# A change to a kernel

A Trainium2 kernel in Tile for eight cores. Each change is traced through the code before it is run; then its result is given, and at the end why.

## The kernel

This version passes the check below.

~~~python
import numpy as np
import concourse.bass as bass
from concourse import mybir
f32 = mybir.dt.float32
bf16 = mybir.dt.bfloat16
u32 = mybir.dt.uint32
Act = mybir.ActivationFunctionType
Alu = mybir.AluOpType
AX = mybir.AxisListType
NB, T, D = 8, 37, 192
NT = NB * T
GRP = [(0, 3), (3, 3), (6, 2)]
CAP = int(1.25 * 64 * T * 2 / 8)
NREL = 2 * T - 1
def input_shard_spec():
    return {"x": (("core_a", "core_b", "hbm"), None, None, None)}
def _consts():
    import ml_dtypes
    n37 = np.arange(111) % T
    cb = np.zeros((128, 128 + 4 * 111 + NREL), np.float32)
    cb[:, :128] = np.eye(128)
    o = 128
    cb[n37, o + np.arange(111)] = 1.0
    cb[37, o:o + 111] = (n37 == 0)
    cb[38, o:o + 111] = (n37 != 0)
    o += 111
    cb[40, o:o + 111] = (n37 != 0)
    o += 111
    cb[39, o:o + 111] = 1.0
    o += 111
    cb[41, o:o + 111] = 1.0
    o += 111
    pos = np.arange(-T + 1, T, dtype=np.float32)
    pr = np.exp(np.log(T + 1) / 16).astype(np.float32)
    cw = pr ** np.arange(1, 17, dtype=np.float32) - np.float32(1.0)
    emb = (cw[None] > np.abs(pos)[:, None]).astype(np.float32)
    pe = np.concatenate([emb, np.sign(pos)[:, None] * emb], -1)
    cb[:32, o:o + NREL] = pe.T
    dl = np.zeros((8, 8), np.float32)
    for p in range(8):
        dl[p, :p] = 2.0 ** -25
        dl[p, p] = -4.0
    return cb.astype(ml_dtypes.bfloat16), dl
def kernel(tc, ins, outs):
    nc = tc.nc
    out = outs[0]
    x = ins["x"]
    cb_np, dl_np = _consts()
    cb_d = nc.inline_tensor(cb_np, name="cb_const")
    dl_d = nc.inline_tensor(dl_np, name="dl_const")
    RP = 8 * NREL
    rd = nc.dram_tensor("rel_scratch", [4, 128, RP], bf16)
    nc.scalar.preload_act_table_set("natural_log_exp_and_others")
    from contextlib import ExitStack
    with ExitStack() as es:
        cp = es.enter_context(tc.sbuf_pool(name="cp", bufs=1))
        wk = es.enter_context(tc.sbuf_pool(name="wk", bufs=2))
        sm = es.enter_context(tc.sbuf_pool(name="sm", bufs=3))
        pp_cm = tc.psum_pool(name="pp", bufs=8)
        pp = pp_cm.__enter__()
        pa_cm = tc.sbuf_pool(name="pa", bufs=1)
        pa = pa_cm.__enter__()
        def persist(shape, dt, name):
            return cp.tile(shape, dt, name=name)
        def mmt(shape, name, dt=f32):
            return pp.tile(shape, dt, name=name, tag="mm", bufs=8)
        XN = [pa.tile([48, 1536], bf16, name=f"xn{c}") for c in range(3)]
        XW = [pa.tile([48, 6, 256], bf16, name=f"xw{c}") for c in range(3)]
        Wf = pa.tile([128, 2, 3, D], bf16, name="wlin")
        Gl = persist([128, 2, 3], bf16, "ln1g")
        Bl = persist([128, 2, 3], bf16, "ln1b")
        cb = persist([128, 128 + 4 * 111 + NREL], bf16, "cb")
        ROWS = persist([42, D], bf16, "rows")
        Wq = persist([96, 2, 512], bf16, "wq")
        Wk = persist([96, 2, 512], bf16, "wk_")
        Wv = persist([96, 2, 768], bf16, "wv")
        Wo = persist([96, 8, D], bf16, "wo")
        Wrk = persist([32, 512], bf16, "wrk")
        rb = persist([128, 2, 4], bf16, "rb")
        Wg = persist([96, 2, 8], bf16, "wg")
        b2 = persist([8, D], bf16, "b2")
        delta = persist([128, 8], f32, "delta")
        W1 = persist([97, 8, 2, 768], bf16, "w1")
        W2 = [persist([128, 2, 3, 2, D], bf16, f"w2_{e}") for e in range(4)]
        def xload(c, eng):
            base = x[0:1]
            eng.dma_start(out=XN[c][:], in_=bass.AP(base.tensor, base.offset + c * 9216, [[27648, NB], [1536, 6], [1, 1536]]))
        xload(0, nc.sync)
        nc.scalar.dma_start(out=cb[:], in_=cb_d[:, :])
        xload(1, nc.sync)
        nc.scalar.dma_start(out=Wf[:].rearrange("p h c n -> p h (c n)"), in_=ins["L0_tok_W_lin"][:, :].rearrange("(h p c) n -> p h (c n)", h=2, c=3))
        nc.gpsimd.dma_start(out=Gl[:], in_=ins["L0_tok_ln1_g"][:].rearrange("(h p c) -> p h c", h=2, c=3))
        nc.gpsimd.dma_start(out=Bl[:], in_=ins["L0_tok_ln1_b"][:].rearrange("(h p c) -> p h c", h=2, c=3))
        xload(2, nc.sync)
        nc.scalar.dma_start(out=ROWS[0:37], in_=ins["L0_tok_pos_embedding"][0, 0:T])
        nc.scalar.dma_start(out=Wrk[:], in_=ins["L0_attn_Wrk"][:, :])
        nc.sync.dma_start(out=Wq[:], in_=ins["L0_attn_Wq"][:].rearrange("(k p) n -> p k n", p=96))
        nc.gpsimd.dma_start(out=ROWS[37:38], in_=ins["L0_tok_cls_token"][0])
        for i, key in ((38, "L0_tok_ln2_b"), (39, "L0_attn_bo"), (40, "L0_tok_ln2_g"), (41, "L0_tok_b_lin")):
            nc.gpsimd.dma_start(out=ROWS[i:i + 1], in_=ins[key][:].unsqueeze(0))
        nc.sync.dma_start(out=Wk[:], in_=ins["L0_attn_Wk"][:].rearrange("(k p) n -> p k n", p=96))
        nc.sync.dma_start(out=Wv[:], in_=ins["L0_attn_Wv"][:].rearrange("(k p) n -> p k n", p=96))
        nc.sync.dma_start(out=Wo[:], in_=ins["L0_attn_Wo"][:].rearrange("(h p) n -> p h n", p=96))
        nc.gpsimd.dma_start(out=rb[:, 0], in_=ins["L0_attn_r_w_bias"][:].rearrange("(a c) k -> (c k) a", c=2))
        nc.gpsimd.dma_start(out=rb[:, 1], in_=ins["L0_attn_r_r_bias"][:].rearrange("(a c) k -> (c k) a", c=2))
        nc.gpsimd.dma_start(out=Wg[:], in_=ins["L0_ffn_Wg"][:].rearrange("(k p) n -> p k n", p=96))
        nc.gpsimd.dma_start(out=b2[:], in_=ins["L0_ffn_b2"][:, :])
        pid = nc.gpsimd.partition_id()
        nc.gpsimd.dma_start(out=delta[:], in_=dl_d[bass.ds(pid, 1), :].broadcast_to([128, 8]))
        for e in range(4):
            nc.gpsimd.dma_start(out=W1[0:96, 2 * e:2 * e + 2].rearrange("p e k n -> p (e k) n"), in_=ins["L0_ffn_W1"][2 * e:2 * e + 2].rearrange("e (k p) n -> p (e k) n", p=96))
        nc.gpsimd.dma_start(out=W1[96:97, :, 0], in_=ins["L0_ffn_b1"][:, :].unsqueeze(0))
        identb = cb[:, 0:128]
        sel = [cb[0:42, 128 + 111 * i:128 + 111 * (i + 1)] for i in range(4)]
        peb = cb[0:32, 128 + 444:128 + 444 + NREL]
        ones = persist([128, 128], bf16, "ones")
        nc.vector.memset(ones[:], 1.0)
        epst = persist([128, 1], f32, "epst")
        nc.vector.memset(epst[:], 1e-5)
        XT = pa.tile([128, 6, NB, T], bf16, name="xtok")
        X2 = pa.tile([128, 6, NB, T], bf16, name="xsq")
        hnT = [persist([96, 2, nb, 64], bf16, f"hnT{g}") for g, (b0, nb) in enumerate(GRP)]
        Q2 = [persist([128, 4, nb, 64], bf16, f"q2{g}") for g, (b0, nb) in enumerate(GRP)]
        KZ = [persist([128, 4, nb, 2, T], bf16, f"kz{g}") for g, (b0, nb) in enumerate(GRP)]
        rkZ = persist([128, 4, 2, NREL], bf16, "rkz")
        RK = [persist([128, 8, T], bf16, f"rk{j}") for j in range(4)]
        PP = [persist([128, 8, 64], bf16, f"pp{j}") for j in range(4)]
        PL = persist([128, 3, 9], f32, "pl")
        xT = persist([97, 2, NT], bf16, "xT")
        GW = pa.tile([128, 6, D + 1], bf16, name="gw")
        nc.vector.memset(XT[:, :, :, 0:1], 0.0)
        nc.vector.memset(X2[:, :, :, 0:1], 0.0)
        pwarm = mmt([128, 128], "warm")
        for i in range(24):
            nc.tensor.matmul(pwarm[:], lhsT=ones[:], rhs=ones[:], start=True, stop=True)
        nc.vector.memset(GW[:, :, D:D + 1], 1.0)
        nc.vector.memset(rkZ[:], 0.0)
        for g in range(3):
            nc.vector.memset(hnT[g][:, :, :, T:64], 0.0)
            nc.vector.memset(Q2[g][:, :, :, T:64], 0.0)
        for g in range(3):
            nc.vector.memset(KZ[g][0:64, :, :, 1, :], 0.0)
            nc.vector.memset(KZ[g][64:128, :, :, 0, :], 0.0)
        for j in range(4):
            nc.gpsimd.memset(RK[j][32:64], 0.0)
            nc.gpsimd.memset(RK[j][96:128], 0.0)
            nc.gpsimd.memset(PP[j][:, :, T:64], 0.0)
        nc.gpsimd.memset(PL[:], 0.0)
        nc.gpsimd.memset(xT[96:97], 1.0)
        identf = persist([128, 128], f32, "identf")
        nc.gpsimd.tensor_copy(identf[:], identb)
        rbf = persist([128, 2, 4], f32, "rbf")
        nc.gpsimd.tensor_copy(rbf[:], rb[:])
        dB = persist([128, 4], bf16, "dB")
        nc.gpsimd.tensor_tensor(out=dB[:], in0=rb[:, 0], in1=rb[:, 1], op=Alu.subtract)
        WgF = persist([96, 2, 8], f32, "wgf")
        nc.gpsimd.tensor_copy(WgF[:], Wg[:])
        b2f = persist([8, D], f32, "b2f")
        nc.gpsimd.tensor_copy(b2f[:], b2[:])
        iota = persist([128, NT], f32, "iota")
        nc.gpsimd.iota(iota[:], pattern=[[1, NT]], base=0, channel_multiplier=0, allow_small_or_imprecise_dtypes=True)
        tri = [persist([128, NT], bf16, f"tri{g}") for g in range(3)]
        for g in range(3):
            nc.gpsimd.memset(tri[g][:], 1.0)
            nc.gpsimd.affine_select(out=tri[g][:], in_=tri[g][:], pattern=[[1, NT]], compare_op=Alu.is_gt, fill=0.0, base=-111 * g, channel_multiplier=-1)
        Glf = persist([128, 2, 3], f32, "glf")
        nc.vector.tensor_copy(Glf[:], Gl[:])
        for c in range(3):
            pt = mmt([128, 12, 48], "ps_xt", bf16)
            xw = XW[c][:].rearrange("p w (a q) -> p w a q", q=16)
            xs = XN[c][:].rearrange("p (a w q) -> p w a q", w=6, q=16)
            nc.vector.tensor_copy(xw[:, 0:4], xs[:, 0:4])
            nc.scalar.copy(xw[:, 4:6], xs[:, 4:6])
            for hh in range(2):
                for w in range(6):
                    nc.tensor.transpose(pt[:, hh * 6 + w, :], XW[c][:, w, hh * 128:hh * 128 + 128], identb[:48, :48])
            for hh in range(2):
                dst = XT[:, 2 * c + hh, :, 1:T].rearrange("p b (h w) -> p b h w", w=6)
                src = pt[:, hh * 6:hh * 6 + 6, :].rearrange("p w (b h) -> p b h w", h=6)
                if hh == 0:
                    nc.vector.tensor_copy(dst, src)
                else:
                    nc.scalar.copy(dst, src)
            nc.vector.tensor_tensor(out=X2[:, 2 * c, :, 1:T], in0=XT[:, 2 * c, :, 1:T], in1=XT[:, 2 * c, :, 1:T], op=Alu.mult)
            nc.scalar.activation(X2[:, 2 * c + 1, :, 1:T], XT[:, 2 * c + 1, :, 1:T], Act.Square)
        for c in range(3):
            nc.vector.tensor_scalar(out=GW[:, 2 * c, 0:D], in0=Wf[:, 0, c], scalar1=Glf[:, 0, c:c + 1], scalar2=None, op0=Alu.mult)
            nc.scalar.activation(GW[:, 2 * c + 1, 0:D], Wf[:, 1, c], Act.Copy, scale=Glf[:, 1, c:c + 1])
        def rstd_of(var_ap, n, tag):
            l = sm.tile([128, 1], f32, name=f"ln_{tag}")
            nc.scalar.activation(l[:n], var_ap, Act.Ln, bias=epst[:n])
            yield
            r = sm.tile([128, 1], f32, name=f"rs_{tag}")
            ei = nc.scalar.activation(r[:n], l[:n], Act.Exp, scale=-0.5)
            if tag == "l4":
                e1s.append(ei)
            return r
        def lnstats(src, n, tag):
            st = sm.tile([128, 6], f32, name=f"bs_{tag}")
            nc.vector.bn_stats(out=st[:n], in_=src)
            mv = sm.tile([128, 2], f32, name=f"mv_{tag}")
            yield
            nc.vector.bn_aggr(out=mv[:n], in_=st[:n])
            yield
            r = yield from rstd_of(mv[:n, 1:2], n, tag)
            return mv, r
        h = [persist([111, D], f32, f"h{g}") for g in range(3)]
        hb = [persist([111, D], f32, f"hb{g}") for g in range(3)]
        h2 = [persist([111, D], f32, f"h2{g}") for g in range(3)]
        V = [persist([128, 384], bf16, f"v{b}") for b in range(NB)]
        OT = [persist([96, 8, nb * T], bf16, f"ot{g}") for g, (b0, nb) in enumerate(GRP)]
        RS = [persist([128, 8, NREL], bf16, f"rs{j}") for j in range(4)]
        gate = [persist([111, 8], f32, f"gate{g}") for g in range(3)]
        s_bc = persist([111, D], f32, "s_bc")
        c_bc = persist([111, D], f32, "c_bc")
        PB = persist([111, D], f32, "pb")
        g2 = persist([111, D], f32, "g2")
        bo = persist([111, D], f32, "bo")
        def img(b):
            return (0, b) if b < 3 else (1, b - 3) if b < 6 else (2, b - 6)
        e1s, tanhs = [], []
        def after(a, b):
            tc.add_manual_dep(a.ins, b.ins.name, mybir.DependencyInfo(mybir.DependencyClass.NoSync, mybir.DependencyReason.DATA), reason="order")
        def drive(gens):
            gens = list(gens)
            while gens:
                nxt = []
                for gen in gens:
                    try:
                        next(gen)
                        nxt.append(gen)
                    except StopIteration:
                        pass
                gens = nxt
        def delayed(gen, k):
            for _ in range(k):
                yield
            yield from gen
        def tables():
            ps = mmt([128, 4, NREL], "ps_rk")
            for m in range(4):
                nc.tensor.matmul(ps[:, m], lhsT=Wrk[:, m * 128:(m + 1) * 128], rhs=peb, start=True, stop=True)
            for c in range(2):
                nc.vector.tensor_copy(rkZ[c * 64:c * 64 + 64, :, c, :], ps[c * 64:c * 64 + 64])
        def rows_s():
            ps = mmt([111, D], "ps_s")
            for j in range(6):
                nc.tensor.matmul(ps[:], lhsT=ones[:, 0:111], rhs=GW[:, j, 0:D], start=(j == 0), stop=(j == 5))
            nc.scalar.copy(s_bc[:], ps[:])
            ps = mmt([111, D], "ps_c")
            nc.tensor.matmul(ps[:], lhsT=sel[3], rhs=ROWS[:], start=True, stop=False)
            for j in range(6):
                nc.tensor.matmul(ps[:], lhsT=Bl[:, j % 2, j // 2:j // 2 + 1].broadcast_to([128, 111]), rhs=Wf[:, j % 2, j // 2], start=False, stop=(j == 5))
            nc.scalar.copy(c_bc[:], ps[:])
        def rows_b():
            for i, dst in enumerate((PB, g2, bo)):
                ps = mmt([111, D], "ps_row")
                nc.tensor.matmul(ps[:], lhsT=sel[i], rhs=ROWS[:], start=True, stop=True)
                nc.scalar.copy(dst[:], ps[:])
        def tok(g):
            b0, nb = GRP[g]
            n = nb * T
            ps = mmt([111, D + 4], "ps_tok")
            for j in range(6):
                nc.tensor.matmul(ps[:n, 0:D + 1], lhsT=XT[:, j, b0:b0 + nb].rearrange("p b t -> p (b t)"), rhs=GW[:, j], start=(j == 0), stop=(j == 5))
            for j in range(6):
                nc.tensor.matmul(ps[:n, D + 2:D + 3], lhsT=X2[:, j, b0:b0 + nb].rearrange("p b t -> p (b t)"), rhs=ones[:, 0:1], start=(j == 0), stop=(j == 5))
            if g == 0:
                rows_s()
                rows_b()
            yield
            mu = sm.tile([128, 1], f32, name="mu1")
            nc.vector.tensor_scalar(out=mu[:n], in0=ps[:n, D:D + 1], scalar1=1.0 / 768, scalar2=None, op0=Alu.mult)
            yield
            mq = sm.tile([128, 1], f32, name="mq1")
            nc.vector.tensor_tensor(out=mq[:n], in0=mu[:n], in1=mu[:n], op=Alu.mult)
            yield
            vr = sm.tile([128, 1], f32, name="vr1")
            nc.vector.scalar_tensor_tensor(out=vr[:n], in0=ps[:n, D + 2:D + 3], scalar=1.0 / 768, in1=mq[:n], op0=Alu.mult, op1=Alu.subtract)
            yield
            rs = yield from rstd_of(vr[:n], n, "l1")
            yield
            nm = sm.tile([128, 1], f32, name="nm1")
            nc.vector.scalar_tensor_tensor(out=nm[:n], in0=mu[:n], scalar=-1.0, in1=rs[:n], op0=Alu.mult, op1=Alu.mult)
            yield
            t1 = wk.tile([111, D], f32, name="t1", bufs=3)
            nc.vector.scalar_tensor_tensor(out=t1[:n], in0=s_bc[:n], scalar=nm[:n], in1=c_bc[:n], op0=Alu.mult, op1=Alu.add)
            yield
            y = wk.tile([111, D], f32, name="y", bufs=3)
            nc.vector.scalar_tensor_tensor(out=y[:n], in0=ps[:n, 0:D], scalar=rs[:n], in1=t1[:n], op0=Alu.mult, op1=Alu.add)
            yield
            mv, rs = yield from lnstats(y[:n], n, "l2")
            yn = wk.tile([111, D], f32, name="yn")
            nc.vector.scalar_tensor_tensor(out=yn[:n], in0=y[:n], scalar=mv[:n, 0:1], in1=g2[:n], op0=Alu.subtract, op1=Alu.mult)
            yield
            nc.vector.scalar_tensor_tensor(out=h[g][:n], in0=yn[:n], scalar=rs[:n], in1=PB[:n], op0=Alu.mult, op1=Alu.add)
            nc.gpsimd.tensor_tensor(out=hb[g][:n], in0=h[g][:n], in1=bo[:n], op=Alu.add)
            yield
            mv, rs = yield from lnstats(h[g][:n], n, "l3")
            hn = wk.tile([111, D], bf16, name="hn")
            nc.vector.tensor_scalar(out=hn[:n], in0=h[g][:n], scalar1=mv[:n, 0:1], scalar2=rs[:n], op0=Alu.subtract, op1=Alu.mult)
            yield
            pt = mmt([96, 2, 128], "ps_hT", bf16)
            for k in range(2):
                nc.tensor.transpose(pt[:, k, 0:n], hn[:n, k * 96:(k + 1) * 96], identb[:n, :n])
            nc.scalar.copy(hnT[g][:, :, :, 0:T], pt[:, :, 0:n].rearrange("p k (b t) -> p k b t", t=T))
        def q_(g):
            b0, nb = GRP[g]
            n = nb * T
            ps = mmt([128, 4, n], "ps_q")
            for m in range(4):
                for k in range(2):
                    nc.tensor.matmul(ps[:, m], lhsT=Wq[:, k, m * 128:(m + 1) * 128], rhs=hnT[g][:, k, :, 0:T], start=(k == 0), stop=(k == 1))
            nc.vector.scalar_tensor_tensor(out=Q2[g][:, :, :, 0:T].rearrange("p m b t -> p (m b) t"), in0=ps[:].rearrange("p m (b t) -> p (m b) t", t=T), scalar=0.125, in1=rbf[:, 1, :].unsqueeze(2).broadcast_to([128, 4, n]), op0=Alu.mult, op1=Alu.add)
        def k_(g):
            b0, nb = GRP[g]
            n = nb * T
            ps = mmt([128, 4, n], "ps_k")
            for m in range(4):
                for k in range(2):
                    nc.tensor.matmul(ps[:, m], lhsT=Wk[:, k, m * 128:(m + 1) * 128], rhs=hnT[g][:, k, :, 0:T], start=(k == 0), stop=(k == 1))
            nc.scalar.copy(KZ[g][0:64, :, :, 0, :].rearrange("p m b t -> p (m b) t"), ps[0:64].rearrange("p m (b t) -> p (m b) t", t=T))
            nc.vector.tensor_copy(KZ[g][64:128, :, :, 1, :].rearrange("p m b t -> p (m b) t"), ps[64:128].rearrange("p m (b t) -> p (m b) t", t=T))
        def v_(g):
            b0, nb = GRP[g]
            for b in range(b0, b0 + nb):
                ps = mmt([128, 4, 96], "ps_v")
                for k in range(2):
                    for c in range(2):
                        wv = Wv[:, k, :].rearrange("p (a c v) -> p c a v", c=2, v=96)[:, c]
                        nc.tensor.matmul(ps[64 * c:64 * c + 64], lhsT=hnT[g][:, k, b - b0, :], rhs=wv, start=(k == 0), stop=(k == 1))
                if b % 3 == 2:
                    nc.vector.tensor_copy(V[b][:], ps[:].rearrange("p a v -> p (a v)"))
                else:
                    nc.scalar.copy(V[b][:], ps[:].rearrange("p a v -> p (a v)"))
        def rel(j):
            for u in range(2):
                ps = mmt([128, 2, 2, NREL], "ps_r")
                for i in range(2):
                    g, bi = img(2 * j + i)
                    for mm in range(2):
                        m = u * 2 + mm
                        nc.tensor.matmul(ps[64 * i:64 * i + 64, mm], lhsT=Q2[g][:, m, bi, :], rhs=rkZ[:, m], start=True, stop=True)
                dst = RS[j][:, 4 * u:4 * u + 4, :].rearrange("p h r -> p (h r)")
                srcp = ps[:].rearrange("p a b r -> p (a b r)")
                if u == 0:
                    nc.scalar.copy(dst, srcp)
                else:
                    nc.vector.tensor_copy(dst, srcp)
            nc.sync.dma_start(out=rd[j], in_=RS[j][:].rearrange("p h r -> p (h r)"))
        def rel_back(j):
            for i in range(2):
                base = rd[j]
                sk = bass.AP(base.tensor, base.offset + 64 * i * RP + T - 1, [[RP - 1, T], [NREL, 8], [1, T]])
                last = nc.sync.dma_start(out=RK[j][64 * i:64 * i + T], in_=sk)
            return last
        def attn(j):
            S = mmt([128, 8, T], "S")
            for i in range(2):
                r = slice(64 * i, 64 * i + 64)
                g, bi = img(2 * j + i)
                for m in range(4):
                    o = S[r, 2 * m:2 * m + 2, :]
                    nc.tensor.matmul(o, lhsT=Q2[g][:, m, bi, :], rhs=KZ[g][:, m, bi], start=(m == 0), stop=False, skip_group_check=True)
                    nc.tensor.matmul(o, lhsT=dB[:, m:m + 1].broadcast_to([128, 64]), rhs=KZ[g][:, m, bi], start=False, stop=False, skip_group_check=True)
                nc.tensor.matmul(S[r], lhsT=identb[:, r], rhs=RK[j][:], start=False, stop=True, skip_group_check=True)
            yield
            mx = sm.tile([128, 8], f32, name="mx")
            nc.vector.tensor_reduce(out=mx[:], in_=S[:], axis=AX.X, op=Alu.max)
            yield
            sd = wk.tile([128, 8, T], f32, name="sd")
            nc.vector.tensor_tensor(out=sd[:], in0=S[:], in1=mx[:].unsqueeze(2).broadcast_to([128, 8, T]), op=Alu.subtract)
            ex = wk.tile([128, 8, T], f32, name="ex")
            nc.scalar.activation(ex[:], sd[:], Act.Exp)
            yield
            su = sm.tile([128, 8], f32, name="su")
            nc.vector.tensor_reduce(out=su[:], in_=ex[:], axis=AX.X, op=Alu.add)
            ri = sm.tile([128, 8], f32, name="ri")
            nc.vector.reciprocal(ri[:], su[:])
            nc.gpsimd.tensor_tensor(out=PP[j][:, :, 0:T], in0=ex[:], in1=ri[:].unsqueeze(2).broadcast_to([128, 8, T]), op=Alu.mult)
            yield
            yield
            pt = mmt([128, 4, 128], "ptp", bf16)
            for m in range(4):
                nc.tensor.transpose(pt[:, m], PP[j][:, 2 * m:2 * m + 2, :].rearrange("p a s -> p (a s)"), identb)
            PT = wk.tile([128, 8, T], bf16, name="PT")
            nc.scalar.copy(PT[:], pt[:].rearrange("p m (i t) -> p (m i) t", i=2)[:, :, 0:T])
            yield
            for c in range(2):
                po = mmt([96, 4, 2, T], f"po{c}")
                for m in range(4):
                    for i in range(2):
                        nc.tensor.matmul(po[:, m, i], lhsT=V[2 * j + i][64 * c:64 * c + T, m * 96:(m + 1) * 96], rhs=PT[64 * c:64 * c + T, 2 * m + i, :], start=True, stop=True)
                def evac(dst, src):
                    if c == 0:
                        nc.vector.tensor_copy(dst, src)
                    else:
                        nc.scalar.copy(dst, src)
                if j == 1:
                    for i in range(2):
                        g, bi = img(2 + i)
                        evac(OT[g][:, c::2, bi * T:(bi + 1) * T], po[:, :, i])
                else:
                    g, bi = img(2 * j)
                    evac(OT[g][:, c::2, bi * T:(bi + 2) * T], po[:].rearrange("p m i t -> p m (i t)"))
        def wo(g):
            b0, nb = GRP[g]
            n = nb * T
            tsl = slice(b0 * T, b0 * T + n)
            ps = mmt([111, D], "ps_wo")
            for hh in range(8):
                nc.tensor.matmul(ps[:n], lhsT=OT[g][:, hh, :], rhs=Wo[:, hh], start=(hh == 0), stop=(hh == 7))
            yield
            nc.vector.tensor_tensor(out=h2[g][:n], in0=ps[:n], in1=hb[g][:n], op=Alu.add)
            yield
            mv, rs = yield from lnstats(h2[g][:n], n, "l4")
            xf = wk.tile([111, D], f32, name="xf")
            nc.vector.tensor_scalar(out=xf[:n], in0=h2[g][:n], scalar1=mv[:n, 0:1], scalar2=rs[:n], op0=Alu.subtract, op1=Alu.mult)
            yield
            pt = mmt([96, 2, 128], "ps_xT")
            for k in range(2):
                nc.tensor.transpose(pt[:, k, 0:n], xf[:n, k * 96:(k + 1) * 96], identf[:n, :n])
            xTf = wk.tile([96, 2, 111], f32, name="xTf")
            nc.vector.tensor_copy(xTf[:, :, 0:n], pt[:, :, 0:n])
            nc.scalar.copy(xT[0:96, :, tsl], pt[:, :, 0:n])
            yield
            pg = mmt([111, 8], "ps_g")
            for k in range(2):
                nc.tensor.matmul(pg[:n], lhsT=xTf[:, k, 0:n], rhs=WgF[:, k], start=(k == 0), stop=(k == 1))
            yield
            lg = sm.tile([128, 8], f32, name="lg")
            nc.vector.tensor_copy(lg[:n], pg[:n])
            yield
            m8 = sm.tile([128, 8], f32, name="m8")
            nc.vector.max(out=m8[:n], in_=lg[:n])
            yield
            df = sm.tile([128, 1], f32, name="df")
            nc.vector.tensor_tensor(out=df[:n], in0=m8[:n, 1:2], in1=m8[:n, 0:1], op=Alu.subtract)
            th = sm.tile([128, 1], f32, name="th")
            tanhs.append(nc.scalar.activation(th[:n], df[:n], Act.Tanh, scale=0.5))
            i8 = sm.tile([128, 8], u32, name="i8")
            nc.vector.max_index(out=i8[:n], in_max=m8[:n], in_values=lg[:n])
            yield
            i8f = sm.tile([128, 2], f32, name="i8f")
            nc.vector.tensor_copy(i8f[:n], i8[:n, 0:2])
            yield
            o1 = sm.tile([128, 8], f32, name="o1")
            nc.vector.tensor_scalar(out=o1[:n], in0=iota[:n, 0:8], scalar1=i8f[:n, 0:1], scalar2=None, op0=Alu.is_equal)
            w0 = sm.tile([128, 1], f32, name="w0")
            nc.vector.tensor_scalar(out=w0[:n], in0=th[:n], scalar1=-0.5, scalar2=0.5, op0=Alu.mult, op1=Alu.add)
            o2 = sm.tile([128, 8], f32, name="o2")
            nc.vector.tensor_scalar(out=o2[:n], in0=iota[:n, 0:8], scalar1=i8f[:n, 1:2], scalar2=None, op0=Alu.is_equal)
            yield
            nc.vector.tensor_scalar(out=PL[:n, g, 8:9], in0=w0[:n], scalar1=0.75, scalar2=None, op0=Alu.subtract)
            nc.vector.tensor_tensor(out=PL[:n, g, 0:8], in0=o1[:n], in1=o2[:n], op=Alu.add)
            post.append((g, n, w0, th, o1, o2))
        def gates():
            for g, n, w0, th, o1, o2 in post:
                w1 = sm.tile([128, 1], f32, name="w1")
                nc.gpsimd.tensor_scalar(out=w1[:n], in0=th[:n], scalar1=0.5, scalar2=0.5, op0=Alu.mult, op1=Alu.add)
                gt = sm.tile([128, 8], f32, name="gt")
                nc.gpsimd.tensor_scalar(out=gt[:n], in0=o1[:n], scalar1=w0[:n], scalar2=None, op0=Alu.mult)
                g2t = sm.tile([128, 8], f32, name="g2t")
                nc.gpsimd.tensor_scalar(out=g2t[:n], in0=o2[:n], scalar1=w1[:n], scalar2=None, op0=Alu.mult)
                nc.gpsimd.tensor_tensor(out=gate[g][:n], in0=g2t[:n], in1=gt[:n], op=Alu.add)
        post = []
        drive([delayed(tok(0), 0), delayed(tok(1), 2), delayed(tok(2), 4)])
        pa_cm.__exit__(None, None, None)
        pb = es.enter_context(tc.sbuf_pool(name="pb", bufs=1, reuse_waits="tile"))
        tables()
        q_(0)
        q_(1)
        rel(0)
        k_(0)
        q_(2)
        rel(1)
        rel(2)
        v_(0)
        rel(3)
        for j in range(4):
            last = rel_back(j)
        for e in range(4):
            dw = nc.sync.dma_start(out=W2[e][:].rearrange("p e k r n -> p (e k) (r n)"), in_=ins["L0_ffn_W2"][2 * e:2 * e + 2].rearrange("e (k p r) n -> p (e k) (r n)", p=128, r=2))
            after(dw, last)
        k_(1)
        v_(1)
        k_(2)
        v_(2)
        drive([delayed(attn(j), j) for j in range(4)])
        drive([delayed(wo(g), g) for g in range(3)])
        pp_cm.__exit__(None, None, None)
        G = persist([128, 8, 27], f32, "G")
        grp8 = [list(range(8))]
        with tc.collective(replica_groups=grp8, shared_outs=[G[:]], sems=1) as cc:
            (recv,) = cc.sems
            cc.remote_dma_broadcast_einops(G[:], PL[:].rearrange("p a b -> p (a b)"), remote_sem=recv, repeat="R p f -> S p R f")
            cc.wait_inc(recv, 16, acquire=[G[:]])
        pre = nc.scalar.preload_act_table_set("gelu_and_others")
        for i_ in e1s:
            after(pre, i_)
        for i_ in tanhs:
            after(i_, pre)
        gates()
        pq_cm = tc.psum_pool(name="pq", bufs=1, reuse_waits="tile")
        pq = pq_cm.__enter__()
        Hs = [pb.tile([128, 6, NT], bf16, name=f"hs{e}") for e in range(8)]
        def up(e, c0, c1):
            for q in range(3):
                ph = pq.tile([128, 2, 512], f32, name="ph", tag="ph", bufs=3)
                for r in range(2):
                    cs = slice(q * 256 + r, q * 256 + 256, 2)
                    nc.tensor.matmul(ph[:, r, c0:c1], lhsT=W1[:, e, 0, cs], rhs=xT[:, 0, c0:c1], start=True, stop=False)
                    nc.tensor.matmul(ph[:, r, c0:c1], lhsT=W1[0:96, e, 1, cs], rhs=xT[0:96, 1, c0:c1], start=False, stop=True)
                after(nc.scalar.activation(Hs[e][:, 2 * q:2 * q + 2, c0:c1], ph[:, :, c0:c1], Act.Gelu), pre)
        acc = [persist([111, D], f32, f"acc{g}") for g in range(3)]
        OB = [persist([nb * T, D], bf16, f"ob{g}") for g, (b0, nb) in enumerate(GRP)]
        OUTR = [pb.tile([nb * T, 8, D], bf16, name=f"outr{g}") for g, (b0, nb) in enumerate(GRP)]
        for e in range(3):
            up(e, 0, 222)
        for e in range(3):
            up(e, 222, NT)
        pw = pq.tile([128, NT], f32, name="pw", tag="pr", bufs=1)
        for g, (b0, nb) in enumerate(GRP):
            n = nb * T
            nc.tensor.transpose(pw[:, b0 * T:b0 * T + n], PL[:n, g, 8:9].broadcast_to([n, 128]), identf[:n, :n])
        OW = persist([128, NT], f32, "OW")
        nc.vector.tensor_copy(OW[:], pw[:])
        C = [pb.tile([128, NT], bf16, name=f"C{q}") for q in range(27)]
        Mb = persist([128, 27, 8], bf16, "Mb")
        nc.vector.tensor_copy(Mb[:, 24:27], PL[:, :, 0:8])
        for g in range(3):
            c1 = wk.tile([128, NT], f32, name="c1")
            nc.vector.scalar_tensor_tensor(out=c1[:], in0=OW[:], scalar=PL[:, g, 8:9], in1=tri[g][:], op0=Alu.is_equal, op1=Alu.mult)
            nc.vector.scalar_tensor_tensor(out=C[24 + g][:], in0=OW[:], scalar=PL[:, g, 8:9], in1=c1[:], op0=Alu.is_lt, op1=Alu.add)
        Gv = G[:].rearrange("p r (a b) -> p r a b", b=9)
        nc.vector.tensor_copy(Mb[:, 0:24].rearrange("p (r a) e -> p r a e", a=3), Gv[:, :, :, 0:8])
        Ga = persist([128, 8, 3], f32, "Ga")
        nc.vector.tensor_tensor(out=Ga[:], in0=Gv[:, :, :, 8], in1=delta[:].unsqueeze(2).broadcast_to([128, 8, 3]), op=Alu.add)
        for q in range(24):
            nc.vector.tensor_scalar(out=C[q][:], in0=OW[:], scalar1=Ga[:, q // 3, q % 3:q % 3 + 1], scalar2=None, op0=Alu.is_lt)
        for e in range(3, 7):
            up(e, 0, NT)
        pr = pq.tile([8, NT], f32, name="pr", tag="pr2", bufs=1)
        for i, q in enumerate([24, 25, 26] + list(range(24))):
            nc.tensor.matmul(pr[:], lhsT=Mb[:, q], rhs=C[q][:], start=(i == 0), stop=(i == 26))
        kT = persist([8, NT], f32, "kT")
        nc.vector.tensor_scalar(out=kT[:], in0=pr[:], scalar1=float(CAP), scalar2=None, op0=Alu.is_lt)
        up(7, 0, NT)
        pq_cm.__exit__(None, None, None)
        pz = es.enter_context(tc.psum_pool(name="pz", bufs=8, reuse_waits="tile"))
        def pzt(shape, name):
            return pz.tile(shape, f32, name=name, tag="z", bufs=8)
        of = out[:].rearrange("(r b) t d -> r (b t) d", r=8)
        def keep(g):
            b0, nb = GRP[g]
            n = nb * T
            ts = slice(b0 * T, b0 * T + n)
            pk = pzt([111, 8], "pk")
            nc.tensor.transpose(pk[:n], kT[:, ts], identf[:8, :8])
            nc.vector.tensor_tensor(out=gate[g][:n], in0=gate[g][:n], in1=pk[:n], op=Alu.mult)
            yield
            pk = pzt([8, 128], "pk2")
            nc.tensor.transpose(pk[:, :n], gate[g][:n], identf[:n, :n])
            gT = sm.tile([8, 128], f32, name="gT")
            nc.vector.tensor_copy(gT[:, :n], pk[:, :n])
            yield
            pk = pzt([111, D], "pk3")
            nc.tensor.matmul(pk[:n], lhsT=gT[:, :n], rhs=b2f[:], start=True, stop=True)
            nc.vector.tensor_tensor(out=acc[g][:n], in0=h2[g][:n], in1=pk[:n], op=Alu.add)
        def down(g):
            b0, nb = GRP[g]
            n = nb * T
            ts = slice(b0 * T, b0 * T + n)
            for e in range(8):
                py = pzt([111, D], "py")
                for m in range(6):
                    nc.tensor.matmul(py[:n], lhsT=Hs[e][:, m, ts], rhs=W2[e // 2][:, e % 2, m // 2, m % 2], start=(m == 0), stop=(m == 5))
                if g == 0 and e == 0:
                    drive([keep(0), keep(1), keep(2)])
                dst = OB[g][:] if e == 7 else acc[g][:n]
                nc.vector.scalar_tensor_tensor(out=dst, in0=py[:n], scalar=gate[g][:n, e:e + 1], in1=acc[g][:n], op0=Alu.mult, op1=Alu.add)
            with tc.collective(replica_groups=grp8, shared_outs=[OUTR[g][:]], sems=1) as cc:
                (recv,) = cc.sems
                cc.remote_dma_broadcast_einops(OUTR[g][:], OB[g][:], remote_sem=recv, repeat="R p f -> S p R f")
                cc.wait_inc(recv, 16, acquire=[OUTR[g][:]])
            nc.sync.dma_start(out=of[:, ts].rearrange("r p d -> p r d"), in_=OUTR[g][:])
        for g in range(3):
            down(g)
~~~

## The check

Each version is built for the chip and then run in the instruction-level simulator with its race detector on. The run must end, and the outputs must be finite and agree with the reference within bounds. A version can fail by a data race, a semaphore race, a deadlock, NaN or inf, wrong values, a read of memory that it has not written, or a refusal by the build. The simulator fills memory that was never written with NaN and refuses most reads of bytes that still belong to an earlier tile. Tile gives a tile its slot at its first write; tiles of one tag take their slots in the order in which the code first writes them, while other ready work may be reordered; a deadlock over slots is found when the kernel is built.

## Change 1, to the kernel above

~~~diff
--- before.py
+++ after.py
@@ -93,18 +93,18 @@
         nc.gpsimd.dma_start(out=Bl[:], in_=ins["L0_tok_ln1_b"][:].rearrange("(h p c) -> p h c", h=2, c=3))
         xload(2, nc.sync)
         nc.scalar.dma_start(out=ROWS[0:37], in_=ins["L0_tok_pos_embedding"][0, 0:T])
-        nc.scalar.dma_start(out=Wrk[:], in_=ins["L0_attn_Wrk"][:, :])
+        nc.sync.dma_start(out=ROWS[37:38], in_=ins["L0_tok_cls_token"][0])
+        for i, key in ((38, "L0_tok_ln2_b"), (39, "L0_attn_bo"), (40, "L0_tok_ln2_g"), (41, "L0_tok_b_lin")):
+            (nc.scalar if i % 2 else nc.sync).dma_start(out=ROWS[i:i + 1], in_=ins[key][:].unsqueeze(0))
+        nc.sync.dma_start(out=Wrk[:], in_=ins["L0_attn_Wrk"][:, :])
         nc.sync.dma_start(out=Wq[:], in_=ins["L0_attn_Wq"][:].rearrange("(k p) n -> p k n", p=96))
-        nc.gpsimd.dma_start(out=ROWS[37:38], in_=ins["L0_tok_cls_token"][0])
-        for i, key in ((38, "L0_tok_ln2_b"), (39, "L0_attn_bo"), (40, "L0_tok_ln2_g"), (41, "L0_tok_b_lin")):
-            nc.gpsimd.dma_start(out=ROWS[i:i + 1], in_=ins[key][:].unsqueeze(0))
+        nc.sync.dma_start(out=rb[:, 0], in_=ins["L0_attn_r_w_bias"][:].rearrange("(a c) k -> (c k) a", c=2))
+        nc.sync.dma_start(out=rb[:, 1], in_=ins["L0_attn_r_r_bias"][:].rearrange("(a c) k -> (c k) a", c=2))
         nc.sync.dma_start(out=Wk[:], in_=ins["L0_attn_Wk"][:].rearrange("(k p) n -> p k n", p=96))
         nc.sync.dma_start(out=Wv[:], in_=ins["L0_attn_Wv"][:].rearrange("(k p) n -> p k n", p=96))
+        nc.sync.dma_start(out=Wg[:], in_=ins["L0_ffn_Wg"][:].rearrange("(k p) n -> p k n", p=96))
+        nc.sync.dma_start(out=b2[:], in_=ins["L0_ffn_b2"][:, :])
         nc.sync.dma_start(out=Wo[:], in_=ins["L0_attn_Wo"][:].rearrange("(h p) n -> p h n", p=96))
-        nc.gpsimd.dma_start(out=rb[:, 0], in_=ins["L0_attn_r_w_bias"][:].rearrange("(a c) k -> (c k) a", c=2))
-        nc.gpsimd.dma_start(out=rb[:, 1], in_=ins["L0_attn_r_r_bias"][:].rearrange("(a c) k -> (c k) a", c=2))
-        nc.gpsimd.dma_start(out=Wg[:], in_=ins["L0_ffn_Wg"][:].rearrange("(k p) n -> p k n", p=96))
-        nc.gpsimd.dma_start(out=b2[:], in_=ins["L0_ffn_b2"][:, :])
         pid = nc.gpsimd.partition_id()
         nc.gpsimd.dma_start(out=delta[:], in_=dl_d[bass.ds(pid, 1), :].broadcast_to([128, 8]))
         for e in range(4):
@@ -130,9 +130,11 @@
         GW = pa.tile([128, 6, D + 1], bf16, name="gw")
         nc.vector.memset(XT[:, :, :, 0:1], 0.0)
         nc.vector.memset(X2[:, :, :, 0:1], 0.0)
-        pwarm = mmt([128, 128], "warm")
-        for i in range(24):
-            nc.tensor.matmul(pwarm[:], lhsT=ones[:], rhs=ones[:], start=True, stop=True)
+        wz = persist([128, 512], bf16, "wz")
+        nc.gpsimd.memset(wz[:], 0.0)
+        pwarm = mmt([128, 512], "warm")
+        for i in range(15):
+            nc.tensor.matmul(pwarm[:], lhsT=ones[:], rhs=wz[:], start=True, stop=True)
         nc.vector.memset(GW[:, :, D:D + 1], 1.0)
         nc.vector.memset(rkZ[:], 0.0)
         for g in range(3):
@@ -166,11 +168,14 @@
         Glf = persist([128, 2, 3], f32, "glf")
         nc.vector.tensor_copy(Glf[:], Gl[:])
         for c in range(3):
+            nc.vector.tensor_scalar(out=GW[:, 2 * c, 0:D], in0=Wf[:, 0, c], scalar1=Glf[:, 0, c:c + 1], scalar2=None, op0=Alu.mult)
+            nc.vector.tensor_scalar(out=GW[:, 2 * c + 1, 0:D], in0=Wf[:, 1, c], scalar1=Glf[:, 1, c:c + 1], scalar2=None, op0=Alu.mult)
+        for c in range(3):
             pt = mmt([128, 12, 48], "ps_xt", bf16)
             xw = XW[c][:].rearrange("p w (a q) -> p w a q", q=16)
             xs = XN[c][:].rearrange("p (a w q) -> p w a q", w=6, q=16)
-            nc.vector.tensor_copy(xw[:, 0:4], xs[:, 0:4])
-            nc.scalar.copy(xw[:, 4:6], xs[:, 4:6])
+            nc.vector.tensor_copy(xw[:, 0:3], xs[:, 0:3])
+            nc.scalar.copy(xw[:, 3:6], xs[:, 3:6])
             for hh in range(2):
                 for w in range(6):
                     nc.tensor.transpose(pt[:, hh * 6 + w, :], XW[c][:, w, hh * 128:hh * 128 + 128], identb[:48, :48])
@@ -181,11 +186,7 @@
                     nc.vector.tensor_copy(dst, src)
                 else:
                     nc.scalar.copy(dst, src)
-            nc.vector.tensor_tensor(out=X2[:, 2 * c, :, 1:T], in0=XT[:, 2 * c, :, 1:T], in1=XT[:, 2 * c, :, 1:T], op=Alu.mult)
-            nc.scalar.activation(X2[:, 2 * c + 1, :, 1:T], XT[:, 2 * c + 1, :, 1:T], Act.Square)
-        for c in range(3):
-            nc.vector.tensor_scalar(out=GW[:, 2 * c, 0:D], in0=Wf[:, 0, c], scalar1=Glf[:, 0, c:c + 1], scalar2=None, op0=Alu.mult)
-            nc.scalar.activation(GW[:, 2 * c + 1, 0:D], Wf[:, 1, c], Act.Copy, scale=Glf[:, 1, c:c + 1])
+            nc.vector.tensor_tensor(out=X2[:, 2 * c:2 * c + 2], in0=XT[:, 2 * c:2 * c + 2], in1=XT[:, 2 * c:2 * c + 2], op=Alu.mult)
         def rstd_of(var_ap, n, tag):
             l = sm.tile([128, 1], f32, name=f"ln_{tag}")
             nc.scalar.activation(l[:n], var_ap, Act.Ln, bias=epst[:n])
@@ -207,7 +208,7 @@
         h = [persist([111, D], f32, f"h{g}") for g in range(3)]
         hb = [persist([111, D], f32, f"hb{g}") for g in range(3)]
         h2 = [persist([111, D], f32, f"h2{g}") for g in range(3)]
-        V = [persist([128, 384], bf16, f"v{b}") for b in range(NB)]
+        V = [persist([128, 768], bf16, f"v{j}") for j in range(4)]
         OT = [persist([96, 8, nb * T], bf16, f"ot{g}") for g, (b0, nb) in enumerate(GRP)]
         RS = [persist([128, 8, NREL], bf16, f"rs{j}") for j in range(4)]
         gate = [persist([111, 8], f32, f"gate{g}") for g in range(3)]
@@ -247,6 +248,7 @@
             for j in range(6):
                 nc.tensor.matmul(ps[:], lhsT=ones[:, 0:111], rhs=GW[:, j, 0:D], start=(j == 0), stop=(j == 5))
             nc.scalar.copy(s_bc[:], ps[:])
+        def rows_c():
             ps = mmt([111, D], "ps_c")
             nc.tensor.matmul(ps[:], lhsT=sel[3], rhs=ROWS[:], start=True, stop=False)
             for j in range(6):
@@ -267,7 +269,6 @@
                 nc.tensor.matmul(ps[:n, D + 2:D + 3], lhsT=X2[:, j, b0:b0 + nb].rearrange("p b t -> p (b t)"), rhs=ones[:, 0:1], start=(j == 0), stop=(j == 5))
             if g == 0:
                 rows_s()
-                rows_b()
             yield
             mu = sm.tile([128, 1], f32, name="mu1")
             nc.vector.tensor_scalar(out=mu[:n], in0=ps[:n, D:D + 1], scalar1=1.0 / 768, scalar2=None, op0=Alu.mult)
@@ -284,7 +285,11 @@
             nc.vector.scalar_tensor_tensor(out=nm[:n], in0=mu[:n], scalar=-1.0, in1=rs[:n], op0=Alu.mult, op1=Alu.mult)
             yield
             t1 = wk.tile([111, D], f32, name="t1", bufs=3)
-            nc.vector.scalar_tensor_tensor(out=t1[:n], in0=s_bc[:n], scalar=nm[:n], in1=c_bc[:n], op0=Alu.mult, op1=Alu.add)
+            if g == 0:
+                nc.vector.scalar_tensor_tensor(out=t1[:n], in0=s_bc[:n], scalar=nm[:n], in1=c_bc[:n], op0=Alu.mult, op1=Alu.add)
+            else:
+                nc.scalar.activation(t1[:n], s_bc[:n], Act.Copy, scale=nm[:n])
+                nc.gpsimd.tensor_tensor(out=t1[:n], in0=t1[:n], in1=c_bc[:n], op=Alu.add)
             yield
             y = wk.tile([111, D], f32, name="y", bufs=3)
             nc.vector.scalar_tensor_tensor(out=y[:n], in0=ps[:n, 0:D], scalar=rs[:n], in1=t1[:n], op0=Alu.mult, op1=Alu.add)
@@ -298,7 +303,10 @@
             yield
             mv, rs = yield from lnstats(h[g][:n], n, "l3")
             hn = wk.tile([111, D], bf16, name="hn")
-            nc.vector.tensor_scalar(out=hn[:n], in0=h[g][:n], scalar1=mv[:n, 0:1], scalar2=rs[:n], op0=Alu.subtract, op1=Alu.mult)
+            nb_ = sm.tile([128, 1], f32, name="nb_")
+            nc.vector.scalar_tensor_tensor(out=nb_[:n], in0=mv[:n, 0:1], scalar=-1.0, in1=rs[:n], op0=Alu.mult, op1=Alu.mult)
+            yield
+            nc.scalar.activation(hn[:n], h[g][:n], Act.Identity, bias=nb_[:n], scale=rs[:n])
             yield
             pt = mmt([96, 2, 128], "ps_hT", bf16)
             for k in range(2):
@@ -321,18 +329,19 @@
                     nc.tensor.matmul(ps[:, m], lhsT=Wk[:, k, m * 128:(m + 1) * 128], rhs=hnT[g][:, k, :, 0:T], start=(k == 0), stop=(k == 1))
             nc.scalar.copy(KZ[g][0:64, :, :, 0, :].rearrange("p m b t -> p (m b) t"), ps[0:64].rearrange("p m (b t) -> p (m b) t", t=T))
             nc.vector.tensor_copy(KZ[g][64:128, :, :, 1, :].rearrange("p m b t -> p (m b) t"), ps[64:128].rearrange("p m (b t) -> p (m b) t", t=T))
-        def v_(g):
-            b0, nb = GRP[g]
-            for b in range(b0, b0 + nb):
-                ps = mmt([128, 4, 96], "ps_v")
+        def v_(j):
+            hs2 = wk.tile([96, 2, 2, 64], bf16, name="hs2", bufs=4)
+            for i in range(2):
+                g, bi = img(2 * j + i)
+                nc.gpsimd.tensor_copy(hs2[:, :, i], hnT[g][:, :, bi])
+            for u in range(2):
+                ps = mmt([128, 384], "ps_v")
                 for k in range(2):
-                    for c in range(2):
-                        wv = Wv[:, k, :].rearrange("p (a c v) -> p c a v", c=2, v=96)[:, c]
-                        nc.tensor.matmul(ps[64 * c:64 * c + 64], lhsT=hnT[g][:, k, b - b0, :], rhs=wv, start=(k == 0), stop=(k == 1))
-                if b % 3 == 2:
-                    nc.vector.tensor_copy(V[b][:], ps[:].rearrange("p a v -> p (a v)"))
+                    nc.tensor.matmul(ps[:], lhsT=hs2[:, k].rearrange("p i t -> p (i t)"), rhs=Wv[:, k, u * 384:(u + 1) * 384], start=(k == 0), stop=(k == 1))
+                if u == 0:
+                    nc.vector.tensor_copy(V[j][:, 0:384], ps[:])
                 else:
-                    nc.scalar.copy(V[b][:], ps[:].rearrange("p a v -> p (a v)"))
+                    nc.scalar.copy(V[j][:, 384:768], ps[:])
         def rel(j):
             for u in range(2):
                 ps = mmt([128, 2, 2, NREL], "ps_r")
@@ -380,17 +389,19 @@
             nc.gpsimd.tensor_tensor(out=PP[j][:, :, 0:T], in0=ex[:], in1=ri[:].unsqueeze(2).broadcast_to([128, 8, T]), op=Alu.mult)
             yield
             yield
-            pt = mmt([128, 4, 128], "ptp", bf16)
-            for m in range(4):
-                nc.tensor.transpose(pt[:, m], PP[j][:, 2 * m:2 * m + 2, :].rearrange("p a s -> p (a s)"), identb)
+            pt = mmt([128, 8, 64], "ptp", bf16)
+            for i in range(2):
+                r = slice(64 * i, 64 * i + 64)
+                for hh in range(8):
+                    nc.tensor.transpose(pt[r, hh, :], PP[j][r, hh, :], identb[r, r])
             PT = wk.tile([128, 8, T], bf16, name="PT")
-            nc.scalar.copy(PT[:], pt[:].rearrange("p m (i t) -> p (m i) t", i=2)[:, :, 0:T])
+            nc.scalar.copy(PT[:], pt[:, :, 0:T])
             yield
             for c in range(2):
                 po = mmt([96, 4, 2, T], f"po{c}")
                 for m in range(4):
                     for i in range(2):
-                        nc.tensor.matmul(po[:, m, i], lhsT=V[2 * j + i][64 * c:64 * c + T, m * 96:(m + 1) * 96], rhs=PT[64 * c:64 * c + T, 2 * m + i, :], start=True, stop=True)
+                        nc.tensor.matmul(po[:, m, i], lhsT=V[j][64 * i:64 * i + T, (2 * m + c) * 96:(2 * m + c + 1) * 96], rhs=PT[64 * i:64 * i + T, 2 * m + c, :], start=True, stop=True)
                 def evac(dst, src):
                     if c == 0:
                         nc.vector.tensor_copy(dst, src)
@@ -464,28 +475,31 @@
                 nc.gpsimd.tensor_scalar(out=g2t[:n], in0=o2[:n], scalar1=w1[:n], scalar2=None, op0=Alu.mult)
                 nc.gpsimd.tensor_tensor(out=gate[g][:n], in0=g2t[:n], in1=gt[:n], op=Alu.add)
         post = []
-        drive([delayed(tok(0), 0), delayed(tok(1), 2), delayed(tok(2), 4)])
+        rows_c()
+        toks = [tok(0), tok(1), tok(2)]
+        for t_ in toks:
+            next(t_)
+        rows_b()
+        tables()
+        drive([delayed(toks[0], 0), delayed(toks[1], 2), delayed(toks[2], 4)])
         pa_cm.__exit__(None, None, None)
         pb = es.enter_context(tc.sbuf_pool(name="pb", bufs=1, reuse_waits="tile"))
-        tables()
         q_(0)
         q_(1)
         rel(0)
-        k_(0)
         q_(2)
         rel(1)
         rel(2)
-        v_(0)
         rel(3)
+        for g in range(3):
+            k_(g)
         for j in range(4):
             last = rel_back(j)
         for e in range(4):
             dw = nc.sync.dma_start(out=W2[e][:].rearrange("p e k r n -> p (e k) (r n)"), in_=ins["L0_ffn_W2"][2 * e:2 * e + 2].rearrange("e (k p r) n -> p (e k) (r n)", p=128, r=2))
             after(dw, last)
-        k_(1)
-        v_(1)
-        k_(2)
-        v_(2)
+        for j in range(4):
+            v_(j)
         drive([delayed(attn(j), j) for j in range(4)])
         drive([delayed(wo(g), g) for g in range(3)])
         pp_cm.__exit__(None, None, None)
~~~

### Trace

1. The hunks, in order.
   - DMA hunk: `ROWS[37:42]`, `rb`, `Wg` and `b2` move from gpsimd to sync and scalar queues; `Wrk` moves from scalar to sync.
   - Warm-up: new `wz` [128,512] bf16; `pwarm` grows to [128,512] f32; 15 matmuls.
   - Token preparation: `GW` is scaled on Vector before the image loop; the `XW` copy splits 3/3; `X2` becomes one multiply over `2c:2c+2` with column 0 included.
   - `V` becomes four [128,768] tiles.
   - `rows_c` is split out of `rows_s`; `rows_b` is taken out of `tok`.
   - `t1` for g = 1, 2 uses ScalarE then GpSimd; `hn` uses Identity with `nb_` (pool `sm`) as bias.
   - `v_(j)` gathers into `hs2` (pool `wk`, bufs 4) and writes `V[j]`.
   - `attn`: 16 transposes of 64x64 into `pt` [128,8,64]; `po` matmuls read partitions `64 * i`.
   - Driver: `rows_c`, a first `next` on each tok, `rows_b`, `tables`, then the drive; `k_` and `v_` move later.

2. DMA moves. Could a moved load be a cast, which the Trainium skill allows only on the GpSimd queue? `Wg`, `b2` and `rb` are bf16 tiles later widened by `nc.gpsimd.tensor_copy(WgF[:], Wg[:])`, `b2f` and `rbf`, which suggests bf16 sources. The pos rows of the same `ROWS` tile already come by scalar. Input dtypes are not printed, so this rests on that reading. The `rb` source is [[1,128],[128,4]], 512 single-element descriptors, far below the 65,535 per engine. Rows 37 to 41 are all still written: 37, 38 and 40 by sync, 39 and 41 by scalar.

3. Warm-up. `wz` is set by `nc.gpsimd.memset(wz[:], 0.0)` before the matmuls; 512 f32 columns are 2048 bytes, exactly one bank. `pwarm` is never read. `wz` (1 KiB) and `hs2` (4 x 512 B) are small growth, and `V` stays at 8 x 768 = 4 x 1536 = 6144 B.

4. Token preparation. `xw[:, 0:3]` and `xw[:, 3:6]` cover all six w. `GW` blocks 2c and 2c+1 are both scaled by the matching `Glf` column, and the ones column D is set apart. Does `X2` now read an unwritten column 0? `nc.vector.memset(XT[:, :, :, 0:1], 0.0)` writes it first and the product there is 0. Columns 1..36 come from the two copies, hh = 0 and 1, inside the same trip. Closed.

5. Row tables. Is `c_bc`, `PB`, `g2` or `bo` read before it is written? `rows_c()` runs before any tok. The first `next(t_)` stops at the first yield, after the matmuls and, for g = 0, `rows_s`. `rows_b()` follows, and every reader is in a later slice. Closed.

6. Slots of tag "mm", eight. First-write order: warm 0, ps_xt 1-3, ps_c 4, tok0 5, ps_s 6, tok1 7, tok2 8, rows 9-11, ps_rk 12, then ps_hT 13-15. Only the three ps_tok tiles live long, until their `y`. If slots rotate, ps_hT for g=0 takes tok0's slot after `y(0)`, and ps_hT for g=2 takes tok1's after `y(1)`. The drive emits those earlier, so no cycle appears.

7. LayerNorm arithmetic. `t1` = s_bc*nm + c_bc on both branches, with GpSimd operands all in SBUF. `hn` = rs*h + (-mu*rs), equal to the old (h-mu)*rs. `nb_` has three buffers for three groups. `hn` has two: tok2's write comes four rounds after tok0's, and tok0's transposes come one round after its write. Identity is filler in every table set, by the Trainium skill's ScalarE page. Closed.

8. `v_`. For j=0, i=0 and 1 are g 0, bi 0 and 1; for j=1, images 2 and 3 are (0,2) and (1,0); for j=3, (2,0) and (2,1). `hs2[:, :, i]` and `hnT[g][:, :, bi]` are both [96,2,64], padding already zero. The output is [128,384] f32, 1536 B, one bank. `V[j][64i+t, head*96+v]` results. Four `hs2` buffers serve four calls. KZ is written by `k_` before `attn`. Closed.

9. `attn` indices. Transposing `PP[j][r, hh, :]` with `identb[r, r]` gives `pt[64i+s, hh, t]`. The matmul pairs `V[j][64 * i:64 * i + T, (2 * m + c) * 96:...]` with `PT[64 * i:64 * i + T, 2 * m + c, :]`: same head 2m+c, same s, start partitions equal. The values are right if each write lands.

10. Which row tiles write `pt`? For i=0 the operands start at partition 0 and the outputs are partitions 0-63; for i=1 both are 64-127. The eighth transpose of i=0 and the first of i=1 come from different row tiles into one bank but disjoint quadrants. The Trainium skill's PSUM page reports the measured collision per bank x quadrant, though AWS's sentence there speaks of the whole bank. This place is doubtful alone.

11. Which row tiles write `po`? Before: for a fixed c, both operands started at `64 * c`, so bank `po0` had only row tile 0 and `po1` only row tile 64. Now, for c=0, m=0: i=0 has K=37 at partition 0 and writes `po[:, 0, 0]`; i=1 has K=37 at partition 64 and writes `po[:, 0, 1]`. Both outputs are partitions 0-95, quadrants 0 to 2, of one tile of 4*2*37*4 = 1184 bytes, one bank. They alternate 0, 64, 0, 64 over eight consecutive matmuls, the last pair at m=3.

12. Does anything order each pair? The columns are disjoint, so no data dependency exists, and both are on TensorE, which gives queue order only. By the Trainium skill's TensorE page, matmuls in distinct row groups run concurrently, starting about 4 ns apart. The PSUM page says two TensorE writes from different row tiles of one tiling mode into one bank x quadrant raise `PSUM_COLLISION`, or silently give wrong sums when tiny, and that software must keep them apart. With 37 columns each, the overlap is real. Tile's bank tracking orders two different engines, not two TensorE instructions from different row tiles. The suspicion stands.

13. Is such a pair already in the untouched code? `S` uses K=128; the old `v_` split output partitions only, with K=96 from 0; `up` starts at 0 with K=97 and 96; `keep` and `wo` start at 0. No printed bank there mixes row tiles, so nothing shows the check tolerating it.

14. Weighing. Buffers, slots, indices and arithmetic close. What remains is `po`, where row tiles 0 and 64 write the same bank and quadrants back to back with no ordering, in every `attn(j)`; `pt` is a weaker neighbour. The forecast is a PSUM bank conflict between unordered TensorE writes. The remaining doubt is whether the detector models concurrent row tiles.

Verdict before the run: it fails with a data race (chance of passing: 24 in 100).

### Result

The version failed with a data race.

~~~text
concourse.bass_interp.WorkerRaceCondition: Worker process crashed during simulation: 1 (exit code 1), 2 (exit code 1), 3 (exit code 1), 4 (exit code 1), 5 (exit code 1), 6 (exit code 1), 7 (exit code 1), 8 (exit code 1)
Worker 1 raised bass_rust.PsumBankConflict: PSUM bank conflict (core 0): PE WRITE(po0_866) and the earlier PE WRITE(po0_866) both use PSUM bank 5, partitions 0-31, and nothing orders them: the earlier instruction is PE instruction #596 and engine PE is only synchronized with PE instructions through #594. PSUM collision: two Tensor Engine matmuls from different row tiles (stationary operands at SBUF partitions 0 and 64, tiling mode 64x128) write the same PSUM bank quadrant (partitions 0-95 and 0-95) without ordering. The PE array runs different row tiles of one tiling mode concurrently; on trn2 [cut]
Prior Instruction I-867 :  PE Matmult wait:S[Activation_88]>=52 out=[dt.float32@po0_866_set:[[296, 96], [1, 37]]] in=[dt.bfloat16@PT_855_set:[[296, 37], [1, 37]], dt.bfloat16@v0_332_set:[[768, 37], [1, 96]]] start_tensor_calc=True stop_tensor_calc=True tile_size=(64, 128) tile_position=(0, 0) ldweights=False  layer=timed_kernel
Current Instruction I-868 :  PE Matmult out=[dt.float32@po0_866_set+37:[[296, 96], [1, 37]]] in=[dt.bfloat16@PT_855_set+18944:[[296, 37], [1, 37]], dt.bfloat16@v0_332_set+49152:[[768, 37], [1, 96]]] start_tensor_calc=True stop_tensor_calc=True tile_size=(64, 128) tile_position=(64, 0) ldweights=False  layer=timed_kernel
Prior Instruction Traceback:
File "kernel.py", line 503, in kernel
drive([delayed(attn(j), j) for j in range(4)])
File "kernel.py", line 231, in drive
next(gen)
File "kernel.py", line 239, in delayed
yield from gen
File "kernel.py", line 404, in attn
n
~~~

## Trying a fix

Steps 11 and 12 found it: I-867 and I-868 are the `m=0`, `i=0` and `i=1` matmuls of `po0` in bank 5, from row tiles 0 and 64, columns 0 and 37. `po1` has the same slip. One bank per `i` separates the row tiles.

~~~diff
--- before.py
+++ after.py
@@ -398,21 +398,14 @@
             nc.scalar.copy(PT[:], pt[:, :, 0:T])
             yield
-            for c in range(2):
-                po = mmt([96, 4, 2, T], f"po{c}")
-                for m in range(4):
-                    for i in range(2):
-                        nc.tensor.matmul(po[:, m, i], lhsT=V[j][64 * i:64 * i + T, (2 * m + c) * 96:(2 * m + c + 1) * 96], rhs=PT[64 * i:64 * i + T, 2 * m + c, :], start=True, stop=True)
-                def evac(dst, src):
-                    if c == 0:
-                        nc.vector.tensor_copy(dst, src)
-                    else:
-                        nc.scalar.copy(dst, src)
-                if j == 1:
-                    for i in range(2):
-                        g, bi = img(2 + i)
-                        evac(OT[g][:, c::2, bi * T:(bi + 1) * T], po[:, :, i])
+            for i in range(2):
+                po = mmt([96, 8, T], f"po{i}")
+                for hh in range(8):
+                    nc.tensor.matmul(po[:, hh], lhsT=V[j][64 * i:64 * i + T, hh * 96:(hh + 1) * 96], rhs=PT[64 * i:64 * i + T, hh, :], start=True, stop=True)
+                g, bi = img(2 * j + i)
+                dst = OT[g][:, :, bi * T:(bi + 1) * T]
+                if i == 0:
+                    nc.vector.tensor_copy(dst, po[:])
                 else:
-                    g, bi = img(2 * j)
-                    evac(OT[g][:, c::2, bi * T:(bi + 2) * T], po[:].rearrange("p m i t -> p m (i t)"))
+                    nc.scalar.copy(dst, po[:])
         def wo(g):
             b0, nb = GRP[g]
~~~

Each `po` tile now takes matmuls from one row tile only, and two live tiles have different banks. It still holds 8 x 37 f32, 1184 bytes, with two tiles per `attn(j)`, so the slot count is unchanged. Each copy fills all eight heads of one image, also for `j == 1`. The transposes into `pt` use disjoint quadrants. The remaining risk lies in code the first stop hid, chiefly rounding that shifts the routing. Chance of passing: 87 in 100.

The patched version passed the check.

The run confirms the cause: with one `po{i}` per row tile the check passes, a result not run on a chip. The patch cures the fault without adding a wait. It gives up the alternation of row tiles 0 and 64 inside each pair of matmuls and keeps the rest of the change. The printed code shows no other bank quadrant to mend. The other hunks were tested only together, not alone.

## Why change 1 failed

The Trainium skill's PSUM page decides the case: software must order two TensorE writes from different row tiles of one tiling mode into one bank and quadrant, and disjoint columns do not excuse them. Before the change, operands started at `64 * c` with one bank per c, so each bank saw one row tile. The fault is real on trn2 hardware: the page measured error 1004 at four or more columns per matmul.

The trace in hindsight. The forecast was right, for the right cause. Steps 11 and 12 decided it.

Step 1 is wrong where it says that "`k_` and `v_` move later": `k_(0)` does, but `k_(1)` and `k_(2)` move earlier, ahead of the `rel_back` calls and the `W2` loads. Nothing in the verdict rests on it.

Step 10 left `pt` doubtful. The patched version keeps those transposes and passes, so the check accepts different row tiles in different quadrants of one bank. The pass does not show that a chip does, and AWS's sentence about the whole bank leaves that open. Step 14's doubt about the detector is settled: it models concurrent row tiles. Step 2 rested on input dtypes that are not printed, and step 6 on an assumed slot rotation; the pass contradicts neither conclusion.

To carry over. When matmul operands are re-sliced to a new start partition, list for each PSUM bank and quadrant the row tiles that write it: disjoint columns do not separate two row tiles of one tiling mode, and the order of TensorE's queue does not either. Where two row tiles of one tiling mode would write one bank and quadrant, give each its own bank, as here, or make the second write wait until the first has completed.
